# Schedule of the last group of phase 2: dense-tile matmuls beside the gather windows, final normalizations, residual loads and result stores

A Trainium2 kernel in raw Bass, reviewed for correctness before it was run.

## The reference

~~~python
import numpy as np
import jax
import jax.numpy as jnp
def _softmax(x, axis=-1):
    return jax.nn.softmax(x, axis=axis)
def _gelu(x):
    return jax.nn.gelu(x, approximate=True)
def _silu(x):
    return jax.nn.silu(x)
def _sigmoid(x):
    return jax.nn.sigmoid(x)
def _layernorm(x, axis=-1, eps=1e-05):
    m = jnp.mean(x, axis=axis, keepdims=True)
    v = jnp.var(x, axis=axis, keepdims=True)
    return (x - m) / jnp.sqrt(v + eps)
def _scatter_add(tgt, idx, src, axis=0):
    return tgt.at[idx].add(src)
def _segment_sum(src, seg, n):
    return jax.ops.segment_sum(src, seg, n)
kernel_name = 'mk_gnn_resnorm_d1_gnn_r16_9d0d69'
def setup_inputs(seed: int=0):
    np.random.seed(seed)
    _w = jnp.asarray
    def _rec_inputs():
        import jax
        import jax.numpy as jnp
        _gk = jax.random.key(seed)
        x = -0.0003713 + 1 * jax.random.normal(jax.random.fold_in(_gk, 1), (6250, 256), jnp.float32)
        src = jax.random.randint(jax.random.fold_in(_gk, 2), (100000,), 0, 6250, jnp.int32)
        dst = jax.random.randint(jax.random.fold_in(_gk, 3), (100000,), 0, 6250, jnp.int32)
        _o = jnp.argsort(dst, stable=True)
        src = src[_o]
        dst = dst[_o]
        return (x, src, dst)
    x, src, dst = _rec_inputs()
    def _L0_gnn_setup():
        import jax, jax.numpy as jnp
        import numpy as np
        N_NODES = 3125
        def _gcn_layer(h_in, W, b, src, dst, norm_edge, n_nodes):
            h = h_in @ W
            msg = h[src] * norm_edge[:, None]
            agg = jax.ops.segment_sum(msg, dst, num_segments=n_nodes)
            return agg + b
        key = jax.random.key(seed)
        ks = jax.random.split(key, 8)
        n, c_in, c_out = (N_NODES, 256, 256)
        hid = 2 * c_out
        E = 50000
        x = jax.random.normal(ks[0], (n, c_in), dtype=jnp.float32)
        edge_index = jax.random.randint(ks[1], (2, E), 0, n, dtype=jnp.int64)
        def glorot(k, fan_in, fan_out):
            s = jnp.sqrt(6.0 / (fan_in + fan_out)).astype(jnp.float32)
            return jax.random.uniform(k, (fan_in, fan_out), jnp.float32, -s, s)
        return {'x': x, 'edge_index': edge_index, 'W1': glorot(ks[2], c_in, hid), 'b1': jnp.zeros((hid,), jnp.float32), 'W2': glorot(ks[3], hid, hid), 'b2': jnp.zeros((hid,), jnp.float32), 'W3': glorot(ks[4], hid, c_out), 'b3': jnp.zeros((c_out,), jnp.float32)}
    _L0_gnn_all = _L0_gnn_setup()
    _L0_gnn_in = {k: v for k, v in _L0_gnn_all.items() if k in ('W1', 'b1', 'W2', 'b2', 'W3', 'b3')}
    del _L0_gnn_all
    return {'x': x, 'src': src, 'dst': dst, 'L0_gnn_W1': _L0_gnn_in['W1'], 'L0_gnn_b1': _L0_gnn_in['b1'], 'L0_gnn_W2': _L0_gnn_in['W2'], 'L0_gnn_b2': _L0_gnn_in['b2'], 'L0_gnn_W3': _L0_gnn_in['W3'], 'L0_gnn_b3': _L0_gnn_in['b3']}
def reference(x, src, dst, L0_gnn_W1, L0_gnn_b1, L0_gnn_W2, L0_gnn_b2, L0_gnn_W3, L0_gnn_b3):
    import jax
    import jax.numpy as jnp
    def _L0_gnn_ref(x, edge_index, W1, b1, W2, b2, W3, b3):
        import jax, jax.numpy as jnp
        import numpy as np
        N_NODES = 3125
        def _gcn_layer(h_in, W, b, src, dst, norm_edge, n_nodes):
            h = h_in @ W
            msg = h[src] * norm_edge[:, None]
            agg = jax.ops.segment_sum(msg, dst, num_segments=n_nodes)
            return agg + b
        n = x.shape[0]
        loops = jnp.arange(n, dtype=edge_index.dtype)
        src = jnp.concatenate([edge_index[0], loops])
        dst = jnp.concatenate([edge_index[1], loops])
        deg = jax.ops.segment_sum(jnp.ones_like(dst, dtype=x.dtype), dst, num_segments=n)
        dinv = jnp.where(deg > 0, jax.lax.rsqrt(deg), 0.0)
        norm_edge = dinv[src] * dinv[dst]
        h = x
        for W, b in ((W1, b1), (W2, b2), (W3, b3)):
            h = jax.nn.relu(_gcn_layer(h, W, b, src, dst, norm_edge, n))
        return h
    edge_index = jnp.stack([src, dst])
    x = _layernorm(x + _L0_gnn_ref(x, edge_index, L0_gnn_W1, L0_gnn_b1, L0_gnn_W2, L0_gnn_b2, L0_gnn_W3, L0_gnn_b3), axis=-1)
    return x
_drawn_inputs = setup_inputs
def setup_inputs(seed=0):
    import zlib
    import numpy as np
    out = dict(_drawn_inputs(seed))
    spreads = {'L0_gnn_b1': (0.0, 0.267), 'L0_gnn_b2': (0.0, 0.1), 'L0_gnn_b3': (0.0, 0.1)}
    factors = {'L0_gnn_W1': 8.0}
    for name, (base, spread) in spreads.items():
        noise = np.random.default_rng([zlib.crc32(name.encode()), seed]).standard_normal(out[name].shape)
        drawn = base * np.exp(spread * noise) if base else spread * noise
        out[name] = jnp.asarray(drawn.astype(out[name].dtype))
    for name, factor in factors.items():
        out[name] = (out[name] * factor).astype(out[name].dtype)
    return out
~~~

## The kernel before

This version passed the check below.

Parts that the change does not touch are left out, as marked.

~~~python
from contextlib import ExitStack
import concourse.bass as bass
from concourse import mybir
from concourse.alu_op_type import AluOpType as ALU
F32 = mybir.dt.float32
BF16 = mybir.dt.bfloat16
F32R = mybir.dt.float32r
I32 = mybir.dt.int32
ACT = mybir.ActivationFunctionType
AX = mybir.AxisListType
P = 128
SLOTS = 18
FRONT = 9
GROUPS = [range(0, 1), range(1, 3), range(3, 6), range(6, 9), range(9, 12), range(12, 15), range(15, 18)]
SURE = 16
STAY = 12
USED = 4
ORDER = [*range(0, SURE - 1), *range(SURE, SLOTS), SURE - 1]
HOT_DVE = 32
HOT_ACT = 4
HALF = 64
SIDE = 4
HOT = HOT_DVE + HOT_ACT
LAST_PLACES = [(1, 2, 4), (3, 5, 5), (5, 9, 12)]
BIG = 1 << 20
DENSE_1 = 10
DENSE = 28
QUAD = 4
PARTS = 3
NONE = 255
PAIRS = 8
PIECES = [(0, 13), (13, 25), (25, 37), (37, 49)]
LN_EPS = 1e-5
def gnn_program(nc, x, src, dst, W1, b1, W2, b2, W3, b3, out):
    N, C = x.shape
    E = src.shape[0]
    HID = W1.shape[1]
    T = -(-N // P)
    LAST = N - (T - 1) * P
    CH = -(-E // P)
    RA = -(-CH // P)
    COLS = RA * P
    WHOLE = E // P
    REST = E - WHOLE * P
    SWEEP = -(-CH // SLOTS)
    HALVES = 2 * T
    LATE = (T - 1) * P
    KC, KH = C // P, HID // P
    WIDTH = [C, HID, C]
    HSTEPS = -(-CH // (2 * HOT))
    XG = 7
    XSTEPS = T // XG
    GATHER = T - DENSE
    CHUNKS = DENSE * P // (P * QUAD)
    SPAN = P * QUAD // HALF
    PER_HALF = HALF // QUAD
    QUADS = T * QUAD
    GATHER_1 = T - DENSE_1
    PER = 3
    MACRO = GATHER_1 - PER * DENSE_1
    WINDOWS = [0, GATHER_1, GATHER_1 + T]
    SHIFTS = [64, 32, 16, 8, 4, 2, 1]
    X_BY = [(0, 1), (0, 2), (1, 1), (0, 3), (1, 2), (0, 4), (1, 3)]
# ... lines 64 to 70 left out
    GROUP, DENSE_OF = 3, 4
# ... lines 72 to 74 left out
    ROUND, STARTS = 14, (0, 3, 5, 7, 10, 12)
    ROUNDS = (DENSE - DENSE_1) // len(STARTS)
    assert ROUNDS * len(STARTS) == DENSE - DENSE_1 and ROUNDS * ROUND < T - 6 and len(STARTS) % 2 == 0 and ROUND % 2 == 0
    ctx = ExitStack()
    with ctx:
        def sb(name, shape, dt=F32):
            return ctx.enter_context(nc.sbuf_tensor(name, shape, dt))
        def sem(name):
            return ctx.enter_context(nc.semaphore(name))
        table = [nc.dram_tensor(f"table{i}", (T * P, w), F32).ap() for i, w in enumerate(WIDTH)]
        table_parts = [nc.dram_tensor("table0_parts", (T * P, PARTS * C), BF16).ap()]
        places = nc.dram_tensor("places", (SLOTS, P), I32).ap()
        keys = nc.dram_tensor("keys", (COLS + 1, 2 * P), I32).ap()
        built = nc.dram_tensor("built", (DENSE * P, T * P), BF16).ap()
# ... lines 89 to 109 left out
        with nc.sbuf_tensor("rows_r", [P, SLOTS * HID], F32R) as rows_r:
            pass
        rows_flat = sb("rows", [P, SLOTS * HID])
        RING = PIECES[0][1]
# ... lines 114 to 126 left out
        with nc.sbuf_tensor("pairs_r", [P, 2, T, C], F32R) as pairs_r:
# ... lines 128 to 136 left out
        HOT_WORDS = (HALF + HALVES) * HOT_DVE // 2
        works = made_tiles[:, :].bitcast(F32)
        work = [works[:, i * HOT_WORDS:(i + 1) * HOT_WORDS] for i in range(2)]
        ASIDE = 5
# ... lines 141 to 222 left out
        ps_acc = ctx.enter_context(nc.psum_tensor("ps_acc", [P, HID], F32))
        ps_T = ctx.enter_context(nc.psum_tensor("ps_T", [P, HID], F32))
        ps_h = ctx.enter_context(nc.psum_tensor("ps_h", [P, 512], F32))
        ps_o = ctx.enter_context(nc.psum_tensor("ps_o", [P, HID], F32))
        ps_e = [ctx.enter_context(nc.psum_tensor(f"ps_e{i}", [P, 512], F32)) for i in range(2)]
        ps_d = ctx.enter_context(nc.psum_tensor("ps_d", [P, 512], F32))
        ps_l = ctx.enter_context(nc.psum_tensor("ps_l", [P, 512], F32))
# ... lines 230 to 339 left out
        X_UNITS = [(47 - 2 * i, 2, False) for i in range(22)] + [(3, 2, True), (1, 2, True), (0, 1, True)]
        X_DONE = [0, 0, 2, 5, 9, 15, 21, len(X_UNITS)]
        assert T == 49 and ASIDE == 5 and len(X_DONE) <= MACRO
        block = ctx.enter_context(nc.Block())
        def nth(phase, t):
            return phase * T + t
        def nth_of_windows(phase, t):
            return WINDOWS[phase] + t
        def flow_of_dense(k):
            return MACRO + PER + (PER + 1) * k
        def flow_in(m, b):
            return flow_of_dense(m - 1) + (b if b > 0 else -1)
        def tile_of_dense(k):
            return GATHER_1 - 1 + k
        def flow_of_last():
            return T - 2
        def half_in(o):
            for u, start in enumerate(STARTS):
                if o - start in (0, 1):
                    return u, o - start
        def complete_in(o):
            return STARTS.index(o - 2) if o - 2 in STARTS else None
        PAIRS_OF = [(0, 12), (12, 24), (24, 32), (32, 40), (40, 46), (46, T)]
        def place_of(q, layer_1):
            if layer_1:
                return q + DENSE - DENSE_1 - 1
            return DENSE - 1 if isinstance(q, int) and q == DENSE_1 else q - DENSE_1 - 1
        def nth_window(phase, t, per, w):
            return (phase * T + t) * per + w
        def of_gather(g, b):
            return (GROUP + DENSE_OF) * g + 2 * b + 1
        def of_dense(g, d):
            return (GROUP + DENSE_OF) * g + 2 * d
        @block.sync
        def _(sp):
            def edge_loads(to, of, shift, edges_in):
                cut = [(RA - 1) * P * P + shift, WHOLE * P + shift]
                q = WHOLE - (RA - 1) * P
                sp.dma_start(to[:, 0:RA - 1, :],
                             of[shift:cut[0]].rearrange("(a q p) -> q a p", q=P, p=P)).then_inc(edges_in, 16)
                sp.dma_start(to[0:q, RA - 1, :],
                             of[cut[0]:cut[1]].rearrange("(q p) -> q p", p=P)).then_inc(edges_in, 16)
                sp.dma_start(to[q:q + 1, RA - 1, 0:REST - shift],
                             of[cut[1]:E].rearrange("(q p) -> q p", q=1)).then_inc(edges_in, 16)
            sp.sem_inc(made_free, 1)
            sp.sem_inc(y3_free, 1)
            sp.sem_inc(y3_d_free, 1)
            for of in range(2):
                sp.sem_inc(tile_stored[of], 16 * len(PIECES))
            sp.wait_ge(cleared, 1)
            edge_loads(raw_dst, dst, 0, dst_in)
# ... lines 391 to 413 left out
            def phases(per):
                for phase in range(3):
# ... lines 416 to 418 left out
                    else:
                        sp.wait_ge(stored, 16 * T * phase)
                    def own_rows(t, n=None, late=True):
                        if n is None:
                            n = nth(phase, t) if per > 1 else nth_of_windows(phase, t)
                        sp.wait_ge(acc_used, n + 1)
                        if per == 1 and late:
                            sp.wait_ge(slots_used, USED * n + 3)
                        sp.dma_start(acc[:, 0:width], table[phase][bass.ds(t * P, P), :]).then_inc(own_in, 16)
# ... lines 428 to 440 left out
                    def store_x_parts(u):
                        t, n, _ = X_UNITS[u]
                        sp.wait_ge(x_split, u + 1)
                        sp.dma_start(table_parts[0][t * P:(t + n) * P, :].rearrange("(t p) c -> p t c", p=P),
                                     parts[:, t:t + n, :, :].rearrange("p t i c -> p t (i c)")).then_inc(x_parts_stored, 16)
                    def residual(t, n, before):
                        if before is not None:
                            sp.wait_ge(y_step, 2 * before + 1)
                        sp.dma_start(res[0:n, :], x[bass.ds(t * P, n), :]).then_inc(res_in, 16)
                    def result(t, n):
                        sp.wait_ge(y_ready, t + 1)
                        sp.dma_start(out[bass.ds(t * P, n), :], y3[0:n, :]).then_inc(y_stored, 16)
                        sp.wait_ge(y_stored, 16 * t + 16)
                        sp.sem_inc(y3_free, 1)
                    def dense_residual(j, n, before):
                        if before is not None:
                            sp.wait_ge(y_step, 2 * before + 1)
                        sp.dma_start(res_d[0:n, :], x[bass.ds((GATHER + j) * P, n), :]).then_inc(res_d_in, 16)
                    def dense_result(j, n):
                        sp.wait_ge(y_d_ready, j + 1)
                        sp.dma_start(out[bass.ds((GATHER + j) * P, n), :], y3_d[0:n, :]).then_inc(y_d_stored, 16)
                        sp.wait_ge(y_d_stored, 16 * j + 16)
                        sp.sem_inc(y3_d_free, 1)
# ... lines 464 to 471 left out
                    def macro(m, of):
                        for b in range(PER):
                            t = MACRO + PER * m + b
                            pieces = (m, place_of(m, True), of, 2 * b) if b < 2 else ()
                            if b == 1 and not (isinstance(m, int) and m == 0):
# ... lines 477 to 480 left out
                                store_built(*pieces[0:3], pieces[3] + 1)
                            elif isinstance(m, int) and m == DENSE_1 - 1 and b == PER - 1:
                                rows_and_store(T - 1, flow_in(m, b), n=t)
                            else:
                                rows_and_store(t, t - 1 if isinstance(m, int) and m == 0 else flow_in(m, b), *pieces)
                    own_rows(0)
                    if phase < 2 and per > 1:
                        with sp.Fori(1, T) as t:
# ... lines 489 to 505 left out
                    elif phase == 1:
                        def stores(i, o, first=False):
                            for late, pieces in enumerate(((0, 1), (2, 3))):
                                for was in range(2):
                                    u = complete_in(o - late + ROUND * was)
                                    if u is not None and not (first and was):
                                        q = DENSE_1 + len(STARTS) * (i - was) + u
                                        for piece in pieces:
                                            store_built(q, place_of(q, False), u % 2, piece)
                        def round_of(i, first=False):
                            for o in range(ROUND):
                                t = ROUND * i + o + 1
                                own_rows(t)
                                stores(i, o, first)
                                store(t - 1, nth(1, t - 1))
# ... lines 521 to 523 left out
                        for o in range(2):
                            t = ROUND * ROUNDS + o + 1
                            own_rows(t)
                            stores(ROUNDS, o)
                            store(t - 1, nth(1, t - 1))
# ... lines 529 to 531 left out
                    elif per > 1:
                        residual(0, P, None)
                        with sp.Fori(1, T - 1) as t:
                            own_rows(t)
                            residual(t, P, t - 1)
                            result(t - 1, P)
                        own_rows(T - 1)
                        residual(T - 1, LAST, T - 2)
                        result(T - 2, P)
                        result(T - 1, LAST)
                    else:
                        residual(0, P, None)
                        dense_residual(0, P, None)
                        def group(g, last=False):
                            for d in range(DENSE_OF):
                                j = DENSE_OF * g + d
                                end = last and d == DENSE_OF - 1
                                if not end:
                                    dense_residual(j + 1, LAST if last and d == DENSE_OF - 2 else P, of_dense(g, d))
                                dense_result(j, LAST if end else P)
                                if d < GROUP:
                                    t = GROUP * g + d
                                    if not (last and d == GROUP - 1):
                                        own_rows(t + 1, late=False)
                                        residual(t + 1, P, of_gather(g, d))
                                    result(t, P)
                        with sp.Fori(0, GROUPS_3 - 1) as g:
                            group(g)
                        group(GROUPS_3 - 1, True)
                sp.wait_ge(stored, 16 * 2 * T)
                if per > 1:
                    sp.wait_ge(y_stored, 16 * T)
                else:
                    sp.wait_ge(y_stored, 16 * GATHER)
                    sp.wait_ge(y_d_stored, 16 * DENSE)
                    sp.wait_ge(x_parts_stored, 16 * len(X_UNITS))
            sp.wait_ge(control_done, 1)
            general = sp.value_load(general_i[0:1, 0:1], min_val=0, max_val=1)
            with sp.If(general == 0):
                phases(1)
            with sp.Else():
                phases(SWEEP)
        @block.gpsimd
        def _(pool):
            nc.gpsimd.iota(few[:, :], pattern=[[1, P]], base=0, channel_multiplier=0).then_inc(iota_done, 1)
            nc.gpsimd.iota(row_i[:, :], pattern=[[0, 1]], base=0, channel_multiplier=1).then_inc(iota_done, 1)
            nc.gpsimd.iota(mask_i, pattern=[[-HALF, SPAN], [QUAD, P]], base=0, channel_multiplier=-1).then_inc(iota_done, 1)
            nc.gpsimd.iota(late_ids[:, :], pattern=[[1, P]], base=LATE, channel_multiplier=0).then_inc(iota_done, 1)
# ... lines 580 to 688 left out
        def _(v_):
# ... lines 690 to 841 left out
            def prepare_early(n, part, to=sel):
# ... lines 843 to 847 left out
                v.tensor_tensor(to[:, k:k + FRONT, :], numbers.unsqueeze(1).broadcast_to([P, FRONT, P]),
                                early_dst[:, k:k + FRONT].unsqueeze(2).broadcast_to([P, FRONT, P]),
                                ALU.is_equal).then_inc((front_ready, back_ready)[part], 1)
            def take_sum(phase, n, tile, first, ps=ps_acc):
                v_.wait_ge(window_done, n + 1)
                if first:
                    v_.wait_ge(own_in, 16 * (tile + 1))
                w = WIDTH[phase]
                v.tensor_tensor(acc[:, 0:w], ps[:, 0:w], acc[:, 0:w], ALU.add).then_inc(sum_taken, 1)
            def normalize(acc_, t, used, used_to, res_, res_in_, n, seq, y3_, y3_free_, ready):
                v.scalar_tensor_tensor(y1[:, :], acc_, dinv[:, bass.ds(t, 1)], b3b[:, :], ALU.mult, ALU.add).then_inc(used, 1)
# ... lines 859 to 871 left out
            def finish(t, taken, used_to, seq):
                v_.wait_ge(sum_taken, taken)
                normalize(acc[:, 0:C], t, acc_used, used_to, res[:, :], res_in, t, seq, y3[:, :], y3_free, y_ready)
            def finish_dense(g, d):
                j, into, seq = DENSE_OF * g + d, d % 2, of_dense(g, d)
                v_.wait_ge(dense_piece, len(PIECES) * (j + 1))
# ... lines 878 to 919 left out
            def one_window():
                def steady(phase, t, odd, hots=None, whole=None, units=None, last=False, in_parts=False, tile=None, next_tile=None, dense=None):
                    n = nth_of_windows(phase, t)
                    t, next_tile = t if tile is None else tile, t + 1 if next_tile is None else next_tile
# ... lines 924 to 937 left out
                    elif phase < 2:
                        v.tensor_copy(idx[:, 1 - odd, :], early_src[:, :]).then_inc(idx_ready, 1)
                    prepare(n, t, base, 1, sel_parts if in_parts else sel)
                def to_next(phase):
# ... lines 942 to 967 left out
                for part in range(2):
                    steady(0, MACRO - 2 + part, (MACRO + part) % 2, (part, 2 * j + part))
                def macro(m, of, odd, build=True):
                    for b in range(PER):
                        part = b - (PER - 2)
                        hots = (2 * (m + 1) + part, 2 * place_of(m + 1, True) + part) if build and part >= 0 else None
                        steady(0, MACRO + PER * m + b, (MACRO + PER * odd + b) % 2, hots,
                               (m, place_of(m, True), of) if b == 0 else None, last=not build and b == PER - 1, in_parts=True,
                               tile=T - 1 if not build and b == PER - 1 else None,
                               next_tile=T - 1 if not build and b == PER - 2 else None)
# ... lines 978 to 983 left out
                def round_of(i, first=False):
                    for o in range(ROUND):
# ... lines 986 to 990 left out
                        for was in range(2):
                            u = complete_in(o + ROUND * was)
                            if u is not None and not (first and was):
                                q = DENSE_1 + len(STARTS) * (i - was) + u
                                complete = (q, place_of(q, False), u % 2)
                        steady(1, ROUND * i + o + 1, (WINDOWS[1] + o + 1) % 2, hots, complete)
                        if o == 2 and not first:
                            n = PAIRS_OF[0][1]
# ... lines 999 to 1003 left out
                for t in range(ROUND * ROUNDS + 1, T):
                    q = DENSE - 1
                    steady(1, t, (WINDOWS[1] + t) % 2, None,
                           (q, place_of(q, False), q % 2) if t == ROUND * ROUNDS + 1 else None, last=t == T - 1)
                    if t >= T - 3:
                        if t == T - 3:
# ... lines 1010 to 1019 left out
                def finish_gathered(g, b):
                    t = GROUP * g + b
                    n = nth_of_windows(2, t)
                    finish(t, n + 2, n + 2, of_gather(g, b))
                def behind(g, b, odd, last=False):
                    t = GROUP * g + b + 1
                    steady(2, t, odd, last=last, dense=(g, b))
                    finish_gathered(g, b)
                    if b == GROUP - 1:
                        finish_dense(g, DENSE_OF - 1)
                with v_.Fori(0, GROUPS_3 // 2) as i:
                    for e in range(2):
                        for b in range(GROUP):
                            behind(2 * i + e, b, (WINDOWS[2] + GROUP * e + b + 1) % 2)
                g = GROUPS_3 - 1
                for b in range(GROUP - 1):
                    behind(g, b, (WINDOWS[2] + GROUP * g + b + 1) % 2, last=b == GROUP - 2)
                finish_dense(g, GROUP - 1)
                n = nth_of_windows(2, GATHER)
                take_sum(2, n - 1, n - 1, True, ps_sums[(n - 1) % 2])
                finish_gathered(g, GROUP - 1)
                finish_dense(g, DENSE_OF - 1)
            def sweeps():
                def tile_sweep(phase, t, prepared=False):
                    tile = nth(phase, t)
                    def one(w, first, prepared=False):
                        n = nth_window(phase, t, SWEEP, w)
                        if not prepared:
                            indices(w * SLOTS, 0)
                            prepare(n, t, w * SLOTS, 0)
                            prepare(n, t, w * SLOTS, 1)
                        v_.wait_ge(sum_taken, n + 1)
                        take_sum(phase, n, tile, first)
                    one(0, True, prepared)
                    with v_.Fori(1, SWEEP) as w:
                        one(w, False)
                    if phase == 2:
                        finish(t, (tile + 1) * SWEEP + 1, tile + 2, t)
                tile_sweep(0, 0, True)
                for phase in range(3):
# ... lines 1060 to 1067 left out
        def _(act):
# ... lines 1069 to 1084 left out
            with act.Fori(0, HSTEPS) as i:
                for b in range(2):
# ... lines 1087 to 1089 left out
                    for c in range(HOT_ACT):
                        nc.scalar.activation(away[:, b, c, 0:HALF], steps_f[:, 0:HALF], ACT.Abs, bias=lo[:, bass.ds(c0 + c, 1)], scale=-1.0)
                        last = nc.scalar.activation(away[:, b, c, HALF:], steps_f[:, 0:HALVES], ACT.Abs,
                                                    bias=hi[:, bass.ds(c0 + c, 1)], scale=-1.0)
                    last.then_inc(away_done, 1)
                    act.wait_ge(away_done, 2 * i + b + 1)
                    nc.scalar.activation(hot_a[b][:, :, :], away[:, b, :, :], ACT.Relu, bias=ones[:, 0:1],
# ... lines 1097 to 1126 left out
            def scale_dense(k, s):
# ... lines 1128 to 1131 left out
                act.sem_inc(dense_1_free, 1)
            def relu_T(ps, bias, m):
                nc.scalar.activation(hT[:, m * P:(m + 1) * P], ps, ACT.Relu,
                                     bias=bias[:, m:m + 1]).then_inc(hT_ready, 1)
# ... lines 1136 to 1189 left out
            def widen(g, x, more=True):
                d, piece = divmod(x, len(PIECES))
                lo_h, hi_h = PIECES[piece]
                whole_x = DENSE_OF * len(PIECES) * g + x
                act.wait_ge(blocks_in[d % 2], 16 * len(PIECES) * (DENSE_OF // 2 * g + d // 2 + 1))
                if not (isinstance(g, int) and whole_x < 2):
                    act.wait_ge(dense_piece, whole_x - 1)
                act.sem_inc(act_step, 1)
                nc.scalar.activation(ring[piece % 2][:, 0:hi_h - lo_h, :], blocks[d % 2][:, lo_h:hi_h, :], ACT.Copy).then_inc(widened, 1)
                if more:
                    act.wait_ge(widened, whole_x + 1)
                    load_blocks(DENSE_OF * g + d + 2, d % 2, piece)
            def deviation(t):
                act.wait_ge(var_ready, 2 * t + 1)
                nc.scalar.activation(sd[:, :], mv[:, 1:2], ACT.Sqrt, bias=eps[:, 0:1]).then_inc(sd_ready, 1)
            def one_window():
# ... lines 1206 to 1283 left out
                widen(0, 0)
                def group(g, first=False, last=False):
                    def pieces(*xs):
                        for x in xs:
                            widen(g, x, not (last and x >= 2 * len(PIECES)))
                    if not first:
                        deviation(of_gather(g - 1, 2))
                    pieces(1)
                    if not first:
                        deviation(of_dense(g - 1, 3))
                    pieces(2, 3, 4, 5)
                    deviation(of_dense(g, 0))
                    pieces(6)
                    deviation(of_gather(g, 0))
                    pieces(7, 8, 9)
                    deviation(of_dense(g, 1))
                    pieces(10, 11)
                    deviation(of_gather(g, 1))
                    pieces(12, 13, 14)
                    deviation(of_dense(g, 2))
                    pieces(15)
                    if not last:
                        widen(g + 1, 0)
                group(0, True)
                with act.Fori(1, GROUPS_3 - 1) as g:
                    group(g)
                g = GROUPS_3 - 1
                group(g, last=True)
                deviation(of_gather(g, 2))
                deviation(of_dense(g, 3))
            def sweeps():
                for phase in range(2):
                    with act.Fori(0, T) as t:
                        tile(phase, t, nth(phase, t), nth(phase, t), SWEEP)
                with act.Fori(0, T) as t:
                    deviation(t)
            act.wait_ge(control_done, 1)
            general = act.value_load(general_i[0:1, 0:1], min_val=0, max_val=1)
            with act.If(general == 0):
                one_window()
            with act.Else():
                sweeps()
        @block.tensor
        def _(pe):
            mm = nc.tensor.matmul
            pe.sem_inc(hot_used, 2)
            pe.sem_inc(sum_taken, 1)
            pe.sem_inc(pair_built, 1)
# ... lines 1332 to 1345 left out
            with pe.Fori(0, HSTEPS) as i:
                for b in range(2):
                    n = 2 * i + b + 1
                    def add(place, tile):
                        return mm(ps_d[0:HALF, 0:HALVES], place, tile, start=False, stop=False, skip_group_check=True)
                    pe.wait_ge(hot_made_v, n)
                    for c in range(HOT_DVE):
                        add(hot_v[b][:, c // SIDE, 0:HALF, c % SIDE], hot_v[b][:, c // SIDE, HALF:, c % SIDE])
                    pe.wait_ge(hot_made_a, n)
                    for c in range(HOT_ACT):
                        last = add(hot_a[b][:, c, 0:HALF], hot_a[b][:, c, HALF:])
                    last.then_inc(hot_used, 1)
            mm(ps_d[0:HALF, 0:HALVES], zeros[:, 0:HALF], zeros[:, 0:HALVES], start=False, stop=True,
               skip_group_check=True).then_inc(deg_done, 1)
# ... lines 1360 to 1364 left out
            for i, mask in enumerate((before_mask, end_mask)):
# ... lines 1366 to 1369 left out
                for h in range(SPAN):
                    ins = mm(to, mask[:, h, :],
                             in_half[:, 2 * GATHER:HALVES].rearrange("p (c h) -> p h c", h=SPAN)[:, h, :],
                             start=False, stop=(h == SPAN - 1), skip_group_check=True)
            ins.then_inc(firsts_done, 1)
# ... lines 1375 to 1383 left out
            def add_slot(to, phase, k, first, in_parts, start, stop):
# ... lines 1385 to 1391 left out
                return mm(to[:, 0:w], sel[:, k, :], rows_of[phase][:, k, 0:w] if first is None else first,
                          start=start, stop=stop)
            def slots(phase, n, ks, first, need=None, beside=None, ps=None, in_parts=False):
                to = ps_acc if ps is None else ps
                for k in ks:
# ... lines 1397 to 1401 left out
                    if k == 0:
                        pe.wait_ge(front_ready, n + 1)
                        pe.wait_ge(sum_taken, n + 1 if ps is None else n)
                    if k == FRONT:
                        pe.wait_ge(back_ready, n + 1)
# ... lines 1407 to 1455 left out
            def dense(g, d, h, first):
                into = d % 2
                if h == 0:
                    pe.wait_ge(dense_taken, DENSE_OF * g + d + 1)
                for piece, (lo_h, hi_h) in enumerate(PIECES):
                    if lo_h <= h < hi_h:
                        if h == lo_h:
                            pe.wait_ge(widened, len(PIECES) * (DENSE_OF * g + d) + piece + 1)
                        counts_of = ring[piece % 2][:, h - lo_h, :]
                        end = h == hi_h - 1
# ... lines 1466 to 1482 left out
            def one_window():
                def steady(phase, t, places, beside=None, s=None, ps=None, in_parts=False, afresh=False, tile=None):
                    n = nth_of_windows(phase, t)
                    if s is None:
# ... lines 1487 to 1493 left out
                        first = its[:, bass.ds(at, 1), :].rearrange("p a w -> p (a w)")
                    at_turn, at_hidden, at_product = places
                    slots(phase, n, ORDER[0:at_turn], first, None, beside, ps, in_parts)
                    if phase < 2:
                        turn(phase, s)
                    slots(phase, n, ORDER[at_turn:at_hidden], None, need, beside, ps, in_parts)
                    if phase == 0:
                        hidden(s)
                    slots(phase, n, ORDER[at_hidden:at_product], None, need, beside, ps, in_parts)
                    if phase < 2:
                        product(phase, s)
                    slots(phase, n, ORDER[at_product:], None, need, beside, ps, in_parts)
                def building(i, start=1):
                    def beside(k):
                        at = ORDER.index(k)
                        if start <= at < start + PAIRS:
                            build(i, at - start)
                    return beside
                def with_dense(g, b, first=False):
                    def beside(k):
                        u = SLOTS * b + ORDER.index(k)
                        n = SLOTS * GROUP
                        for at in range(u * DENSE_OF * T // n, (u + 1) * DENSE_OF * T // n):
                            d, h = divmod(at, T)
                            dense(g, d, h, first)
                    return beside
                def first_window(phase, beside=None):
                    n = nth_of_windows(phase, 0)
                    ps = ps_sums[n % 2]
                    slots(phase, n, ORDER[:-1], rows_of[phase][:, 0, 0:WIDTH[phase]], None, beside, ps)
                    if phase == 1:
                        pe.wait_ge(made_ready, nth(phase, 0))
                    else:
                        pe.wait_ge(late_ready, 1)
                    mm(ps[:, 0:WIDTH[phase]], late[:, :], made[:, 0:WIDTH[phase]], start=False, stop=False)
                    slots(phase, n, ORDER[-1:], None, None, beside, ps)
                PLACES = [(5, 9, 12), (5, 9, SLOTS)]
                steady(0, 1, PLACES[0])
                pe.wait_ge(late_made, 1)
                for k in range(SLOTS):
                    ins = mm(ps_l[:, 0:P], late_hot[:, k, :], first_hot[:, k, :], start=(k == 0), stop=(k == SLOTS - 1))
                ins.then_inc(late_summed, 1)
                steady(0, 2, PLACES[0])
                steady(0, 3, PLACES[0])
                turn_keys()
                with pe.Fori(4, MACRO - 2) as t:
                    steady(0, t, PLACES[0])
                for part in range(2):
                    steady(0, MACRO - 2 + part, PLACES[0], building(part))
                DENSE_CUTS, LAST_CUTS = [0, 11, 29, T], [0, 18, T, T]
                def macro(m, of, builds=True):
                    first = isinstance(m, int) and m == 0
                    for b in range(PER):
                        lo_h, hi_h = (DENSE_CUTS if builds else LAST_CUTS)[b:b + 2]
# ... lines 1548 to 1551 left out
                        def beside(k):
# ... lines 1553 to 1568 left out
                            if at >= start:
                                n, wide = hi_h - lo_h, SLOTS - start
                                dense_1(m, of, range(lo_h + (at - start) * n // wide, lo_h + (at - start + 1) * n // wide))
                        steady(0, MACRO + PER * m + b, places, beside, s, in_parts=True, afresh=first and b == 0 or final,
                               tile=T - 1 if final else None)
                macro(0, 0)
# ... lines 1575 to 1578 left out
                turn(0, T - 1)
                hidden(T - 1)
                product(0, T - 1)
                first_window(1)
                with pe.Fori(0, ROUNDS) as i:
                    for o in range(ROUND):
                        half = half_in(o)
                        steady(1, ROUND * i + o + 1, PLACES[1],
                               building(2 * (DENSE_1 + len(STARTS) * i + half[0]) + half[1]) if half is not None else None,
                               ps=ps_sums[(WINDOWS[1] + o + 1) % 2])
                left = ROUND * ROUNDS + 1
                with pe.Fori(0, (T - 1 - left) // 2) as i:
                    for u in range(2):
                        steady(1, left + 2 * i + u, PLACES[1], ps=ps_sums[(WINDOWS[1] + left + u) % 2])
                for t in range(left + (T - 1 - left) // 2 * 2, T):
                    steady(1, t, LAST_PLACES[1] if t == T - 1 else PLACES[1], ps=ps_sums[(WINDOWS[1] + t) % 2])
                turn(1, nth(1, T - 1))
                product(1, nth(1, T - 1))
                def window_of(g, b, odd, first=False):
                    steady(2, GROUP * g + b, LAST_PLACES[2], with_dense(g, b, first), ps=ps_sums[odd])
                first_window(2, with_dense(0, 0, True))
                for b in range(1, GROUP):
                    window_of(0, b, (WINDOWS[2] + b) % 2, True)
                with pe.Fori(0, GROUPS_3 // 2) as i:
                    for e in range(2):
                        for b in range(GROUP):
                            window_of(2 * i + e + 1, b, (WINDOWS[2] + GROUP * (e + 1) + b) % 2)
            def sweeps():
                def rest(phase, t, w0):
                    with pe.Fori(w0, SWEEP) as w:
                        slots(phase, nth_window(phase, t, SWEEP, w), ORDER, rows_of[phase][:, 0, 0:WIDTH[phase]])
                    if phase < 2:
                        turn(phase, nth(phase, t))
                        if phase == 0:
                            hidden(nth(phase, t))
                        product(phase, nth(phase, t))
                rest(0, 0, 1)
                for phase in range(3):
                    with pe.Fori(1 if phase == 0 else 0, T) as t:
                        rest(phase, t, 0)
            pe.wait_ge(front_scaled, 1)
            pe.wait_ge(back_scaled, 1)
            slots(0, 0, ORDER, rows[:, 0, 0:C])
            pe.wait_ge(control_done, 1)
            pe.wait_ge(weights_in, 16 * 6)
            general = pe.value_load(general_i[0:1, 0:1], min_val=0, max_val=1)
# ... lines 1625 to 1628 left out
_INS = ['x', 'src', 'dst', 'L0_gnn_W1', 'L0_gnn_b1', 'L0_gnn_W2', 'L0_gnn_b2', 'L0_gnn_W3', 'L0_gnn_b3']
def kernel(**inputs):
# ... lines 1631 to 1636 left out
    for name in _INS:
        a = _np.ascontiguousarray(inputs[name])
        arrays[f"in_{name}_dram"] = a
        args.append(nc.dram_tensor(f"in_{name}_dram", a.shape, _mybir.dt.from_np(a.dtype), kind="ExternalInput").ap())
    out = nc.dram_tensor("out_0_dram", inputs["x"].shape, _mybir.dt.float32, kind="ExternalOutput").ap()
    gnn_program(nc, *args, out)
    r = _run(nc, [arrays], core_ids=[0])
    return r.results[0]["out_0_dram"]
~~~

## The change

The change shortens the tail of the last layer. In the last group the 196 dense steps are packed into the first 45 of the 54 gather slots, so the last dense tile finishes half a window before the last gathered tile. The vector engine then normalizes that dense tile while the last window is still being summed. The sequence numbers, the Sqrt order on the scalar engine and the result stores on the sync queue are swapped to match.

~~~diff
--- before.py
+++ after.py
@@ -366,11 +366,13 @@
             return DENSE - 1 if isinstance(q, int) and q == DENSE_1 else q - DENSE_1 - 1
         def nth_window(phase, t, per, w):
             return (phase * T + t) * per + w
         def of_gather(g, b):
-            return (GROUP + DENSE_OF) * g + 2 * b + 1
+            at_end = isinstance(g, int) and g == GROUPS_3 - 1 and b == GROUP - 1
+            return (GROUP + DENSE_OF) * g + 2 * b + 1 + at_end
         def of_dense(g, d):
-            return (GROUP + DENSE_OF) * g + 2 * d
+            at_end = isinstance(g, int) and g == GROUPS_3 - 1 and d == DENSE_OF - 1
+            return (GROUP + DENSE_OF) * g + 2 * d - at_end
         @block.sync
         def _(sp):
             def edge_loads(to, of, shift, edges_in):
                 cut = [(RA - 1) * P * P + shift, WHOLE * P + shift]
@@ -550,15 +552,17 @@
                                     dense_residual(j + 1, LAST if last and d == DENSE_OF - 2 else P, of_dense(g, d))
                                 dense_result(j, LAST if end else P)
                                 if d < GROUP:
                                     t = GROUP * g + d
-                                    if not (last and d == GROUP - 1):
-                                        own_rows(t + 1, late=False)
-                                        residual(t + 1, P, of_gather(g, d))
+                                    if last and d == GROUP - 1:
+                                        continue
+                                    own_rows(t + 1, late=False)
+                                    residual(t + 1, P, of_gather(g, d))
                                     result(t, P)
                         with sp.Fori(0, GROUPS_3 - 1) as g:
                             group(g)
                         group(GROUPS_3 - 1, True)
+                        result(GATHER - 1, P)
                 sp.wait_ge(stored, 16 * 2 * T)
                 if per > 1:
                     sp.wait_ge(y_stored, 16 * T)
                 else:
@@ -1034,12 +1038,12 @@
                 g = GROUPS_3 - 1
                 for b in range(GROUP - 1):
                     behind(g, b, (WINDOWS[2] + GROUP * g + b + 1) % 2, last=b == GROUP - 2)
                 finish_dense(g, GROUP - 1)
+                finish_dense(g, DENSE_OF - 1)
                 n = nth_of_windows(2, GATHER)
                 take_sum(2, n - 1, n - 1, True, ps_sums[(n - 1) % 2])
                 finish_gathered(g, GROUP - 1)
-                finish_dense(g, DENSE_OF - 1)
             def sweeps():
                 def tile_sweep(phase, t, prepared=False):
                     tile = nth(phase, t)
                     def one(w, first, prepared=False):
@@ -1308,10 +1312,10 @@
                 with act.Fori(1, GROUPS_3 - 1) as g:
                     group(g)
                 g = GROUPS_3 - 1
                 group(g, last=True)
+                deviation(of_dense(g, 3))
                 deviation(of_gather(g, 2))
-                deviation(of_dense(g, 3))
             def sweeps():
                 for phase in range(2):
                     with act.Fori(0, T) as t:
                         tile(phase, t, nth(phase, t), nth(phase, t), SWEEP)
@@ -1508,13 +1512,13 @@
                         at = ORDER.index(k)
                         if start <= at < start + PAIRS:
                             build(i, at - start)
                     return beside
-                def with_dense(g, b, first=False):
+                def with_dense(g, b, first=False, last=False):
                     def beside(k):
                         u = SLOTS * b + ORDER.index(k)
-                        n = SLOTS * GROUP
-                        for at in range(u * DENSE_OF * T // n, (u + 1) * DENSE_OF * T // n):
+                        n = SLOTS * GROUP - (SLOTS // 2 if last else 0)
+                        for at in range(u * DENSE_OF * T // n, min((u + 1) * DENSE_OF * T // n, DENSE_OF * T)):
                             d, h = divmod(at, T)
                             dense(g, d, h, first)
                     return beside
                 def first_window(phase, beside=None):
@@ -1593,17 +1597,20 @@
                 for t in range(left + (T - 1 - left) // 2 * 2, T):
                     steady(1, t, LAST_PLACES[1] if t == T - 1 else PLACES[1], ps=ps_sums[(WINDOWS[1] + t) % 2])
                 turn(1, nth(1, T - 1))
                 product(1, nth(1, T - 1))
-                def window_of(g, b, odd, first=False):
-                    steady(2, GROUP * g + b, LAST_PLACES[2], with_dense(g, b, first), ps=ps_sums[odd])
+                def window_of(g, b, odd, first=False, last=False):
+                    steady(2, GROUP * g + b, LAST_PLACES[2], with_dense(g, b, first, last), ps=ps_sums[odd])
                 first_window(2, with_dense(0, 0, True))
                 for b in range(1, GROUP):
                     window_of(0, b, (WINDOWS[2] + b) % 2, True)
-                with pe.Fori(0, GROUPS_3 // 2) as i:
+                with pe.Fori(0, GROUPS_3 // 2 - 1) as i:
                     for e in range(2):
                         for b in range(GROUP):
                             window_of(2 * i + e + 1, b, (WINDOWS[2] + GROUP * (e + 1) + b) % 2)
+                for g in range(GROUPS_3 - 2, GROUPS_3):
+                    for b in range(GROUP):
+                        window_of(g, b, (WINDOWS[2] + GROUP * g + b) % 2, last=g == GROUPS_3 - 1)
             def sweeps():
                 def rest(phase, t, w0):
                     with pe.Fori(w0, SWEEP) as w:
                         slots(phase, nth_window(phase, t, SWEEP, w), ORDER, rows_of[phase][:, 0, 0:WIDTH[phase]])
~~~

## The check

The check is the build for the chip, then a run in the instruction-level simulator with its race detector on. The run must end, and the outputs must be finite and agree with the reference within bounds. The ways it can end:

A. it passes
B. a data race: two accesses to the same memory (SBUF, PSUM or DRAM) that nothing orders, a PSUM bank conflict among them
C. a semaphore race: a wait that different increments can meet, or an increment or clear that is not ordered with a wait and can change what the wait sees
D. deadlock or hang: instructions wait on each other for ever, whether the build finds the cycle, the simulator stops, or the run times out
E. NaN or inf turns up in an output or on the way
F. wrong values: finite, but they differ from the reference by more than the check allows
G. a read of memory that was never written or still holds another tile's data, or an access out of bounds
H. the build refuses the kernel: no space, an operand or instruction that the hardware rules do not allow, or a check of the builder such as low-precision accumulation
I. the chip stops the program with an error

## The review, before the run

Constants: T=49, DENSE=28, GATHER=21, so there are 7 groups of 3 windows and 4 dense tiles. The last group is g=6, with windows 18, 19 and 20.

**Sequence numbers: safe.**
- `of_dense(6,3)` becomes 47 and `of_gather(6,2)` becomes 48.
- The vector engine runs `finish_dense(g, GROUP - 1)` (46), `finish_dense(g, DENSE_OF - 1)` (47), then `finish_gathered(g, GROUP - 1)` (48).
- The scalar engine ends with the deviations 47 and 48 in the same order.
- Loop variables are not `int`, and `g - 1` in the scalar `group` is at most 5, so no other call changes.

**Sync queue: safe.**
- `continue` skips only the last `own_rows`, `residual` and `result` of the last group.
- Tile 27 is then stored, followed by `result(GATHER - 1, P)`. All 21 gathered and 28 dense results are still issued.

**Coverage of dense steps: safe.** With n=45, u=44 ends at 45·196//45 = 196. Later u give empty ranges because of the `min`. Every (d, h) occurs once.

**PE loop split: safe.** Groups 1–4 run in `Fori(0, 2)` and groups 5 and 6 in Python. The parity `(WINDOWS[2] + GROUP * g + b) % 2` agrees with the old one.

**Dense PSUM reuse: plausible.** Tile 3 waits for `dense_taken` of tile 1. In the version before, piece 10 falls at u=34, inside window 3g+1. The scalar engine widens piece 10 only after `deviation(of_dense(g, 1))`. Since that version ran, `finish_dense(g, b)` must come before `take_sum` in the vector `steady`. Tile 1 can therefore be taken before window 19 ends.

**Ring pieces against the scalar engine's fixed order: least trust.** The PE waits at each piece start: `pe.wait_ge(widened, len(PIECES) * (DENSE_OF * g + d) + piece + 1)`. The scalar engine is one in-order stream. The body of its `group` is not re-spaced for the denser packing:

`pieces(10, 11)`, `deviation(of_gather(g, 1))`, `pieces(12, 13, 14)`.

Piece 12 is the first piece of dense tile 3, at step 147.
- Before: 40·196//54 = 145 and 41·196//54 = 148, so step 147 is at u=40. That is window 3g+2, slot position 4. Window 3g+1 is already complete, so its deviation can be reached.
- After: 33·196//45 = 143 and 34·196//45 = 148, so step 147 is at u=33. That is b=1, window 19, slot position 15 of 0–17. Window 19 is still open.

The waits then close a cycle:
1. The PE, inside window 19, runs `dense(6, 3, 0)` and waits for `widened` ≥ 4·27+0+1 = 109.
2. The scalar engine gives the 109th increment in `widen(6, 12)`. It stands before that at `deviation(of_gather(6, 1))`, which waits for `var_ready` ≥ 2·45+1 = 91.
3. The vector engine gives that increment in `finish_gathered(6, 1)`. That needs `sum_taken` for window 19, and `take_sum` waits on `window_done` for window 19.
4. `window_done` for window 19 needs the PE's remaining slots, at positions 15 to 17, behind the stalled `dense(6, 3, 0)`.

No engine can pass. Ring capacity does not help, because the block is program order on the scalar engine, not the `dense_piece` wait.

**Other pieces of the last group.**
- Piece 6 moves to u=17, the last slot of window 18. It needs only `finish_dense(6, 0)`, which does not need window 18 done.
- Piece 7 is at u=19 and needs gathered tile 18, whose window is finished.
- Piece 15 is at u=42 and needs only dense tile 2.
- Piece 12 crosses into a window its own predecessor depends on.

**Numerics and layout.** No operand, dtype, shape or accumulation flag changes. Buffers keep their existing handshakes. The `general == 0` path is the intended one for this input, so the changed tail is executed.

Chances: A 4%, B 1%, C 1%, D 91%, E 0.5%, F 1%, G 0.5%, H 0.5%, I 0.5%.

Forecast: D.

## The result

The version deadlocked.

~~~text
DeadlockException: Deadlock detected!
simulate(): machine quiescent with 10 timeline(s) still parked — deadlock:
  core 0 I-10982: parked on SemWait { wait: SyncWait { sync_type: semaphore, id: 172, ant_name: Some("var_ready"), wait_mode: sem_ge_imm, wait_value: Some(91), wait_reg: None }, receive_overhead_ns: 8 }
  core 0 I-10985: parked on DeviceAcquire { device: Engine { engine: Activation, component: WAIT_STAGE }, role: OTHER, parts: DeviceParts { mask: 65535, mode: 0 } }
  core 0 I-1766: parked on SemWait { wait: SyncWait { sync_type: semaphore, id: 161, ant_name: Some("acc_used"), wait_mode: sem_ge_imm, wait_value: Some(109), wait_reg: None }, receive_overhead_ns: 0 }
  core 0 I-19899: parked on DeviceAcquire { device: Engine { engine: PE, component: WAIT_STAGE }, role: OTHER, parts: DeviceParts { mask: 65535, mode: 0 } }
  core 0 I-19899: parked on SemWait { wait: SyncWait { sync_type: semaphore, id: 203, ant_name: Some("widened"), wait_mode: sem_ge_imm, wait_value: Some(109), wait_reg: None }, receive_overhead_ns: 29 }
  core 0 I-19900: parked on DeviceAcquire { device: Engine { engine: PE, component: WAIT_STAGE }, role: OTHER, parts: DeviceParts { mask: 65535, mode: 0 } }
  core 0 I-19903: parked on DeviceAcquire { device: Engine { engine: PE, component: WAIT_STAGE }, role: OTHER, parts: DeviceParts { mask: 65535, mode: 0 } }
  core 0 I-3412: parked on SemWait { wait: SyncWait { sync_type: semaphore, id: 155, ant_name: Some("opened"), wait_mode: sem_ge_reg, wait_value: None, wait_reg: Some("Pool_tmp_3409") }, receive_overhead_ns: 8 }
  core 0 I-8326: parked on SemWait { wait: SyncWait { sync_type: semaphore, id: 157, ant_name: Some("window_done"), wait_mode: sem_ge_imm, wait_value: Some(108), wait_reg: None }, receive_overhead_ns: 11 }
  Core 0: ACT waits for DVE, DVE waits for PE, PE waits for ACT.
  The program has branches, so an instruction said to be still to come may never run.
  Core 0: ACT is stuck at I-10982 (Activation, kernel.py:1208): var_ready (Sem172) is 90 and must be >= 91. DVE I-8345 (BNStatsAggregate, kernel.py:870) would add 1, but comes 9 instructions after I-8326, where DVE is stuck; 9 more instructions would add to it.
  Core 0: DVE is stuck at I-8326 (EventSemaphore, just before kernel.py:860): window_done (Sem157) is 107 and must be >= 108. PE I-19928 (Matmult, kernel.py:1396) would add 1, but comes 24 instructions after I-19899, where PE is stuck; 5 more instructions would add to it.
[cut]
~~~

## The repair

A later version passed the same check. Against the failing version:

~~~diff
--- before.py
+++ after.py
@@ -1296,20 +1296,22 @@
                     if not first:
                         deviation(of_dense(g - 1, 3))
                     pieces(2, 3, 4, 5)
                     deviation(of_dense(g, 0))
                     pieces(6)
                     deviation(of_gather(g, 0))
                     pieces(7, 8, 9)
                     deviation(of_dense(g, 1))
                     pieces(10, 11)
+                    if last:
+                        pieces(12, 13)
                     deviation(of_gather(g, 1))
-                    pieces(12, 13, 14)
+                    pieces(*(() if last else (12, 13)), 14)
                     deviation(of_dense(g, 2))
                     pieces(15)
                     if not last:
                         widen(g + 1, 0)
                 group(0, True)
                 with act.Fori(1, GROUPS_3 - 1) as g:
                     group(g)
                 g = GROUPS_3 - 1
                 group(g, last=True)
~~~

## Why

**The cause.** The fault starts at `n = SLOTS * GROUP - (SLOTS // 2 if last else 0)` in `with_dense`. In the last group it packs 4·49 = 196 dense steps into 45 slots instead of 54. The ScalarE stream that feeds those steps keeps its old order in `group`: `pieces(10, 11)`, `deviation(of_gather(g, 1))`, `pieces(12, 13, 14)`.

**The arithmetic.** For g = 6, piece 12 is the first piece of dense tile 3 and starts at step 147.
- Before the change, 40·196//54 = 145 and 41·196//54 = 148, so step 147 sits at u = 40. That is position 4 of window 20, and window 19 is already closed.
- After the change, 33·196//45 = 143 and 34·196//45 = 148, so it sits at u = 33. That is position 15 of window 19, with positions 16 and 17 still to come.

**The three waits, each in its engine's code order.**
- PE: `dense(6, 3, 0)` stands before the last slot of window 19. It waits for `widened` ≥ 4·27 + 0 + 1 = 109. The matmul that would raise `window_done` comes 24 instructions later.
- ACT: `deviation(of_gather(6, 1))` stands before `widen(6, 12)`, which gives the 109th `widened`. It waits for `var_ready` ≥ 2·45 + 1 = 91, and the value is 90.
- DVE: `take_sum` of window 19 stands before the normalization of gathered tile 19. `WINDOWS[2]` is 39 + 49 = 88, so n = 107 and it waits for `window_done` ≥ 108; the value is 107. The `BNStatsAggregate` that would add to `var_ready` comes 9 instructions later.

These are the values in the message, which sums them up as "ACT waits for DVE, DVE waits for PE, PE waits for ACT." The sync queue's wait for `acc_used` ≥ 109 fits `own_rows(20)`, which needs the same normalization, so it follows from the cycle. The Pool wait on `opened` is not in the reported cycle, and its code is left out.

**The repair.** Under `if last:` it runs `pieces(12, 13)` before `deviation(of_gather(g, 1))`. `widen(6, 12)` then waits only for loaded blocks and for `dense_piece` ≥ 107, meaning through piece 10 of this group. Piece 10 ends at step 134, which is u = 30, before the PE reaches step 147. PE still waits for ACT at step 147, but the 109th `widened` no longer stands behind ACT's wait for the normalization of gathered tile 19, so window 19 can close, and the sum, the normalization and the deviation follow.

The second line, `pieces(*(() if last else (12, 13)), 14)`, keeps each piece widened exactly once. Without it the last group would widen pieces 12 and 13 twice and break the counts. `last` is a Python value, so the other groups keep their order.

This cures the cycle and does not silence a check: no wait was dropped or lowered. The repaired version keeps the rest of the change, so the swap of sequence numbers 47 and 48, the reordered stores and the split PE loop do not by themselves cause the deadlock.

**Not settled.** Piece 13 starts at step 160, u = 36, the first slot of window 20. Whether moving piece 12 alone would be enough is not shown (not run). Its early move is safe by the printed wait: it needs `dense_piece` ≥ 108, through step 146, which precedes step 147.

## On a chip

It would hang on a chip too (not run): the three waits are ordinary semaphore waits that no engine can satisfy. The Trainium skill, in "TensorE: Matmul & The Clock Gate", says that ScalarE and VectorE queues are strict FIFO and that PE moves only weight loads ahead while matmuls stay in program order, so no reordering on the chip breaks the cycle.

## The review in hindsight

The review was right, in both the letter and the mechanism. The deciding step was to place piece 12 by slot under both packings, "After: 33·196//45 = 143 and 34·196//45 = 148, so step 147 is at u=33", and then to lay it beside the scalar engine's unchanged order `pieces(10, 11)`, `deviation(of_gather(g, 1))`, `pieces(12, 13, 14)`. Its predicted thresholds 109 and 91 are the ones the tool printed.

Its inference that `finish_dense(g, b)` precedes `take_sum` on the vector engine rested on the earlier version having run. It is borne out: `var_ready` stood at 90, so normalization 44, dense tile 1, was done while DVE waited for window 19.

One small gap: the list of other pieces is not complete, and among those it skips are 13 and 14, which stand behind the same deviation as piece 12. They fall at u = 36 and u = 39, inside window 20, which the PE does not reach because it already stalls in window 19, so the verdict does not change.

## What to carry to other kernels

When work on one engine is packed more densely, list every hand-ordered stream on other engines that feeds it and compute at which slot each item is now first needed. An in-order producer must not have, ahead of that item, a wait that depends on the consumer finishing the window in which it needs the item. Matching totals and a free ring buffer do not help, because the order inside the producer's stream alone can close the cycle. Check the special-cased last group separately from the steady loop.
